# A change to a kernel

A Trainium2 kernel in raw Bass. Each change is traced through the code before it is run; then its result is given, and at the end why.

## The inputs

From the reference program:

~~~python
kernel_name = 'mk_seq_preln_d4_jaxref_r8_61da82'
~~~

The reference program's inputs, by name, type and shape:

~~~text
L0_attn_x: float32 [4, 512, 128]
L0_attn_Wq: float32 [128, 128]
L0_attn_Wk: float32 [128, 128]
L0_attn_Wv: float32 [256, 128]
L0_attn_Wg: float32 [256, 128]
L0_attn_Wgk1: float32 [32, 128]
L0_attn_Wgk2: float32 [128, 32]
L0_attn_bgk2: float32 [128]
L0_attn_Wout: float32 [128, 256]
L0_attn_rms_w: float32 [64]
L0_ffn_w_gate: float32 [16, 128]
L0_ffn_w1_e: float32 [16, 64, 128]
L0_ffn_w3_e: float32 [16, 64, 128]
L0_ffn_w2_e: float32 [16, 128, 64]
L0_ffn_w1_s: float32 [128, 128]
L0_ffn_w3_s: float32 [128, 128]
L0_ffn_w2_s: float32 [128, 128]
L1_attn_q_a: float32 [16, 128, 64]
L1_attn_q_b: float32 [16, 64, 8]
L1_attn_k_a: float32 [16, 128, 64]
L1_attn_k_b: float32 [16, 64, 8]
L1_attn_v_w: float32 [128, 128]
L1_attn_v_b: float32 [128]
L1_attn_o_w: float32 [128, 128]
L1_attn_o_b: float32 [128]
L1_ffn_up: float32 [8, 256, 128]
L1_ffn_gate: float32 [8, 256, 128]
L1_ffn_down: float32 [8, 128, 256]
L1_ffn_router: float32 [8, 128]
L1_ffn_w_up_s: float32 [256, 128]
L1_ffn_w_gate_s: float32 [256, 128]
L1_ffn_w_down_s: float32 [128, 256]
L2_attn_ln1_g: float32 [128]
L2_attn_ln1_b: float32 [128]
L2_attn_ln2_g: float32 [128]
L2_attn_ln2_b: float32 [128]
L2_attn_ca_sub_w: float32 [2, 384, 128]
L2_attn_ca_Wl_w: float32 [1, 2]
L2_attn_ca_W_w: float32 [384, 128]
L2_attn_ca_B_w: float32 [384, 128]
L2_attn_ca_sub_b: float32 [2, 384]
L2_attn_ca_Wl_b: float32 [1, 2]
L2_attn_ca_W_b: float32 [384]
L2_attn_ca_B_b: float32 [384]
L2_attn_cp_sub_w: float32 [2, 128, 128]
L2_attn_cp_Wl_w: float32 [1, 2]
L2_attn_cp_W_w: float32 [128, 128]
L2_attn_cp_B_w: float32 [128, 128]
L2_attn_cp_sub_b: float32 [2, 128]
L2_attn_cp_Wl_b: float32 [1, 2]
L2_attn_cp_W_b: float32 [128]
L2_attn_cp_B_b: float32 [128]
L2_attn_cf_sub_w: float32 [2, 512, 128]
L2_attn_cf_Wl_w: float32 [1, 2]
L2_attn_cf_W_w: float32 [512, 128]
L2_attn_cf_B_w: float32 [512, 128]
L2_attn_cf_sub_b: float32 [2, 512]
L2_attn_cf_Wl_b: float32 [1, 2]
L2_attn_cf_W_b: float32 [512]
L2_attn_cf_B_b: float32 [512]
L2_attn_cm_sub_w: float32 [2, 128, 512]
L2_attn_cm_Wl_w: float32 [1, 2]
L2_attn_cm_W_w: float32 [128, 512]
L2_attn_cm_B_w: float32 [128, 512]
L2_attn_cm_sub_b: float32 [2, 128]
L2_attn_cm_Wl_b: float32 [1, 2]
L2_attn_cm_W_b: float32 [128]
L2_attn_cm_B_b: float32 [128]
L2_ffn_w1_w: float32 [512, 128]
L2_ffn_w1_s: float32 [512]
L2_ffn_w2_w: float32 [512, 128]
L2_ffn_w2_s: float32 [512]
L2_ffn_h1_w: float32 [512, 512]
L2_ffn_h1_s: float32 [512]
L2_ffn_h2_w: float32 [512, 512]
L2_ffn_h2_s: float32 [512]
L2_ffn_w3_w: float32 [128, 512]
L2_ffn_w3_s: float32 [128]
L3_attn_Wq: float32 [1024, 128]
L3_attn_bq: float32 [1024]
L3_attn_Wk: float32 [1024, 128]
L3_attn_bk: float32 [1024]
L3_attn_Wv: float32 [1024, 128]
L3_attn_bv: float32 [1024]
L3_attn_Wo: float32 [128, 1024]
L3_attn_bo: float32 [128]
L3_ffn_wg: float32 [128, 8]
L3_ffn_w1: float32 [8, 128, 512]
L3_ffn_b1: float32 [8, 512]
L3_ffn_w2: float32 [8, 512, 128]
L3_ffn_b2: float32 [8, 128]
~~~

## The kernel

This version passes the check below. Parts that the changes do not touch are left out, as marked.

~~~python
from contextlib import ExitStack
import concourse.bass as bass
from concourse import mybir
import numpy as np
STAGES = (0, 1, 2, 3, 4, 5, 6, 7)
ALU = mybir.AluOpType
ACT = mybir.ActivationFunctionType
AX = mybir.AxisListType
F32 = mybir.dt.float32
F32R = mybir.dt.float32r
BF16 = mybir.dt.bfloat16
U32 = mybir.dt.uint32
P = 128
B, S, D = 4, 512, 128
TPC = S // P
NT = B * TPC
T = B * S
# ... lines 18 to 31 left out
        self.eng, self.sem, self.base, self.total, self.n = eng, sem, base, total, 0
# ... lines 33 to 38 left out
    def then(self, ins):
        self.did(ins)
        self.wait()
    def end(self):
        assert self.n == self.total, (self.sem, self.n, self.total)
class Shared:
    def __init__(self, nc, ctx, weights, extra):
        self.nc, self.weights, self.extra = nc, weights, extra
        self.x = ctx.enter_context(nc.sbuf_tensor("x_resid", [P, NT, D], F32))
        self.xnT = ctx.enter_context(nc.sbuf_tensor("xnT", [P, T], F32))
        self.ident = ctx.enter_context(nc.sbuf_tensor("ident", [P, P], F32))
# ... lines 50 to 54 left out
        self.wbuf = [ctx.enter_context(nc.sbuf_tensor(f"wbuf{i}", [P, width[i]], F32)) for i in range(2)]
        self.wsem = {s: ctx.enter_context(nc.semaphore(f"weights_loaded_{s}")) for s in weights}
        if 3 in weights:
            self.fields_cleared = ctx.enter_context(nc.semaphore("fields_cleared"))
            self.sorted_put = ctx.enter_context(nc.semaphore("sorted_rows_put"))
            self.sorted_stored = ctx.enter_context(nc.semaphore("sorted_y_stored"))
# ... lines 61 to 66 left out
    def sem(self, name):
        s = self.sems.enter_context(self.nc.semaphore(name))
        self.fresh.append(s)
        return s
# ... lines 71 to 76 left out
        out, at = {}, 0
        for name, rows, n in self.weights[stage][1]:
# ... lines 79 to 81 left out
    def spare(self, ctx, name, stage, n):
        order = list(self.weights)
        at = order.index(stage) + 1
# ... lines 85 to 88 left out
        return ctx.enter_context(self.nc.sbuf_tensor(name, [P, n], F32))[:, :]
    def gen(self, w):
        out, at = {}, 0
# ... lines 92 to 103 left out
        at = order.index(stage) + 1
# ... lines 105 to 107 left out
    def __init__(self, sh, ctx, tag, ps=None, src=None, keep=None, affine=None, split=False):
# ... lines 109 to 111 left out
            self.hi, self.lo = (ctx.enter_context(nc.sbuf_tensor(f"{tag}_xnT_{m}", [P, T], F32R)) for m in ("hi", "lo"))
            self.s_hi, self.s_lo = sh.sem(f"{tag}_xnT_hi_ready"), sh.sem(f"{tag}_xnT_lo_ready")
        self.sh, self.ps, self.keep, self.affine = sh, ps, keep, affine
        self.src = sh.x if src is None else src
        sb = lambda n, shape: ctx.enter_context(nc.sbuf_tensor(f"{tag}_{n}", shape, F32))
        sem = lambda n: sh.sem(f"{tag}_{n}")
# ... lines 118 to 161 left out
        cs = slice(c * S, (c + 1) * S)
# ... lines 163 to 213 left out
class SplitWeights:
    def __init__(self, sh, ctx, tag, pieces):
        self.nc, self.tag, self.pieces, self.parts = sh.nc, tag, pieces, []
        for n, piece in enumerate(pieces):
            self.parts.append([ctx.enter_context(sh.nc.sbuf_tensor(f"{tag}_w{n}_{m}", [P, piece.shape[1]], F32R))
# ... lines 219 to 228 left out
def ranks(nc, st, rank, s, before, gt, eq, parts=(0, 1, 2)):
# ... lines 230 to 251 left out
GLA_LEVELS = (64, 32, 16, 8, 4, 2, 1)
def gated_linear_attention(sh, stage, heads=4, dk=32, dv=64, rank=32, gate_norm=32.0, rms_eps=1e-5):
    nc, w, tag = sh.nc, sh.w(stage), f"s{stage}"
    E, W = heads * dv, P // TPC
# ... lines 256 to 260 left out
        sb = lambda m, shape, dt=F32: ctx.enter_context(nc.sbuf_tensor(f"{tag}_{m}", shape, dt))
        sem = lambda m: sh.sem(f"{tag}_{m}")
        bank = lambda m, n=1: ctx.enter_context(nc.psum_tensor(f"{tag}_{m}", [P, n, S], F32))
# ... lines 264 to 283 left out
        low = [m for m in GLA_LEVELS if m < W]
# ... lines 285 to 300 left out
        s_y, s_x = sem("y_ready"), sem("x_updated")
        place = {64: 0, 32: 256, 16: 384}
# ... lines 303 to 925 left out
def route_groups(nc, st, part, s, comb, before, gt, eq, small, groups=4, top_groups=2, top=4):
# ... lines 927 to 950 left out
        st.then(nc.vector.scalar_tensor_tensor(out=by_group(masked), in0=wide, scalar=-1.0, in1=by_group(masked),
                                               op0=ALU.add, op1=ALU.add))
# ... lines 953 to 955 left out
        st.then(nc.vector.scalar_tensor_tensor(out=masked, in0=rank, scalar=top - 0.5, in1=s,
                                               op0=ALU.is_lt, op1=ALU.mult))
# ... lines 958 to 962 left out
def routed_ffn(sh, stage, n_exp, f_exp, f_shared, score_func, route, part_steps):
# ... lines 964 to 969 left out
    K, LAG, DEEP = 3 * n_exp, 3, 4
    with ExitStack() as ctx:
        sb = lambda n, shape, dt=F32: ctx.enter_context(nc.sbuf_tensor(f"{tag}_{n}", shape, dt))
        sem = lambda n: sh.sem(f"{tag}_{n}")
        bank = lambda n, shape=(P, S), dt=F32: ctx.enter_context(nc.psum_tensor(f"{tag}_{n}", list(shape), dt))
        ps_gate = [bank(f"gate{i}") for i in range(2)]
        ps_up = [bank(f"up{i}") for i in range(2)]
        ps_comb = [bank(f"comb{i}") for i in range(2)]
        ps_yT = bank("yT")
        ps_route = bank("route")
        ps_combT = ps_route[:, 256:512].bitcast(BF16)
        ln = LayerNorm(sh, ctx, tag, [ps_comb[0], ps_yT], split=True)
        UPP = 2 if units % 2 == 0 else 3
# ... lines 983 to 987 left out
        hidden = sb("hidden", [P, DEEP, S])
        hid_hi, hid_lo = (sb(f"hidden_{m}", [P, DEEP, S], F32R) for m in ("hi", "lo"))
        yT = sb("yT_in_sbuf", [P, S])
# ... lines 991 to 999 left out
        before = sb("before", [P, n_exp, n_exp], BF16)
# ... lines 1001 to 1006 left out
        s_up, s_silu = sem("gate_up_ready"), sem("silu_ready")
        s_gated, s_hidden = sem("gated_done"), sem("hidden_ready")
        s_hi, s_lo = sem("hidden_hi_ready"), sem("hidden_lo_ready")
        s_down, s_yT, s_turned, s_x = sem("down_done"), sem("yT_copied"), sem("y_turned"), sem("x_updated")
# ... lines 1011 to 1099 left out
            def down(n):
                c, u = divmod(n, units)
                pe.wait_ge(s_lo, n + 1)
                if n == 0:
                    pe.wait_ge(ln.ready, B)
                if u == 0 and c >= 1:
                    pe.wait_ge(s_yT, c)
                us = slice(u % UPP * P, (u % UPP + 1) * P)
                if c == 0 and u % UPP == 0:
                    pe.wait_ge(split.s_lo, u // UPP * 3 + 3)
                w_hi, w_lo = split.parts[u // UPP * 3 + 2]
                nc.tensor.matmul(ps_yT[:, :], w_hi[:, us], hid_hi[:, n % DEEP, :], start=(u == 0), stop=False)
                nc.tensor.matmul(ps_yT[:, :], w_lo[:, us], hid_hi[:, n % DEEP, :], start=False, stop=False)
                nc.tensor.matmul(ps_yT[:, :], w_hi[:, us], hid_lo[:, n % DEEP, :], start=False,
                                 stop=(u == units - 1)).then_inc(s_down, 1)
            def turn_y(c):
                pe.wait_ge(s_yT, c + 1)
                pe.wait_ge(s_combT, min(c + 2, B))
                for i in range(TPC):
                    last = nc.tensor.transpose(ps_route[:, i * P:(i + 1) * P], yT[:, i * P:(i + 1) * P],
                                               sh.ident[:, :])
                last.then_inc(s_turned, 1)
# ... lines 1122 to 1152 left out
            def high(n):
                act.wait_ge(s_hidden, n + 1)
                if n >= DEEP:
                    act.wait_ge(s_down, n - DEEP + 1)
                nc.scalar.copy(hid_hi[:, n % DEEP, :], hidden[:, n % DEEP, :]).then_inc(s_hi, 1)
            def take_y(c):
                act.wait_ge(s_down, (c + 1) * units)
                if c:
                    act.wait_ge(s_turned, c)
                nc.scalar.copy(yT[:, :], ps_yT[:, :]).then_inc(s_yT, 1)
# ... lines 1163 to 1234 left out
def sorted_ffn(sh, stage, n_exp=8, f_exp=256, f_shared=256):
# ... lines 1236 to 1238 left out
    J, WIDE, RING = SORT_TILES, 3 * f_exp, 6
    EARLY = B - 1
    n_each = n_exp * TPC
    with ExitStack() as ctx:
        sb = lambda m, shape, dt=F32: ctx.enter_context(nc.sbuf_tensor(f"{tag}_{m}", shape, dt))
        sem = lambda m: sh.sem(f"{tag}_{m}")
        bank = lambda m: ctx.enter_context(nc.psum_tensor(f"{tag}_ps_{m}", [P, S], F32))
        ps_t = [bank(f"turned{i}") for i in range(2)]
        ps_gu = [bank(f"gate_up{i}") for i in range(2)]
        ps_h = [bank(f"hidden{i}") for i in range(2)]
        ps_route, ps_y = bank("route"), bank("y")
# ... lines 1250 to 1253 left out
        before = sb("before", [P, n_exp, n_exp])
# ... lines 1255 to 1261 left out
        top, best = sb("top", [P, TPC]), sb("best", [P, TPC])
# ... lines 1263 to 1272 left out
        rows, rowsT = sb("rows", [P, RING, D + 1]), sb("rowsT", [P, 3, P])
        place_i = sb("place_int", [P, J], U32)
# ... lines 1275 to 1277 left out
        back = sb("back", [P, NT, D])
# ... lines 1279 to 1283 left out
        s_up, s_silu, s_hid = sem("shared_gate_up_ready"), sem("shared_silu_ready"), sem("shared_hidden_ready")
        s_sdown, s_x = sem("shared_down_done"), sem("x_updated")
        s_rows = [sem(f"rows_loaded{i}") for i in range(RING)]
        s_turn, s_rowsT, s_gu = sem("rows_transposed"), sem("rowsT_ready"), sem("gate_up_ready")
        s_esilu, s_hide, s_hturn, s_hidT = sem("silu_ready"), sem("hidden_ready"), sem("hidden_transposed"), sem("hiddenT_ready")
        s_down, s_y, s_placed, s_out = sem("down_done"), sem("y_ready"), sem("places_ready"), sh.sorted_stored
# ... lines 1290 to 1293 left out
        def ps_count(c):
# ... lines 1295 to 1345 left out
        def _(pe):
# ... lines 1347 to 1353 left out
            def count(c):
# ... lines 1355 to 1431 left out
            def down(j):
                pe.wait_ge(s_hidT, j + 1)
                if j >= 2:
                    pe.wait_ge(s_y, j - 1)
                else:
                    pe.wait_ge(*((s_idx, B), (s_x, EARLY))[j])
                for f in range(n_f):
                    w_f = w["experts"][:, 2 * f_exp + f * P:]
                    last = nc.tensor.matmul(ps_out[j % 2][:, 0:D], hidT[:, j % 2, f * P:(f + 1) * P],
                                            w_f[:, bass.ds(at[j], D)], start=(f == 0), stop=(f == n_f - 1))
                last.then_inc(s_down, 1)
# ... lines 1443 to 1595 left out
def ternary_ffn(sh, stage, hid=512):
    nc, w, tag = sh.nc, sh.w(stage), f"s{stage}"
    n = hid // P
    with ExitStack() as ctx:
        sb = lambda m, shape, dt=F32: ctx.enter_context(nc.sbuf_tensor(f"{tag}_{m}", shape, dt))
        sem = lambda m: sh.sem(f"{tag}_{m}")
        bank = lambda m, shape=(P, S): ctx.enter_context(nc.psum_tensor(f"{tag}_{m}", list(shape), F32))
        ps_a = [bank(f"a{i}") for i in range(2)]
        ps_b = [bank(f"b{i}") for i in range(2)]
        ps_y = [bank(f"y{i}", (P, TPC, D)) for i in range(2)]
        ps_t = [bank(f"t{i}") for i in range(2)]
# ... lines 1607 to 1615 left out
        s_up, s_silu, s_h0 = sem("gate_up_ready"), sem("silu_ready"), sem("h0_ready")
        s_p1, s_h1, s_p2, s_h2 = sem("h1_summed"), sem("h1_ready"), sem("h2_summed"), sem("h2_ready")
        hi, lo = ([sb(f"h{i}_{m}", [P, n, S], F32R) for i in range(2)] for m in ("hi", "lo"))
        s_hi, s_lo = ([sem(f"h{i}_{m}_ready") for i in range(2)] for m in ("hi", "lo"))
        s_y, s_x = sem("y_summed"), sem("x_updated")
# ... lines 1621 to 1657 left out
        def _(pe):
# ... lines 1659 to 1663 left out
            for c in range(B):
# ... lines 1665 to 1701 left out
                for k in range(n):
                    pe.wait_ge(s_h2, c * n + k + 1)
                    for i in range(TPC):
                        last = nc.tensor.matmul(ps_y[0][:, i, :], h2[:, k, i * P:(i + 1) * P], w3s[:, k, :],
                                                start=(k == 0 and i == 0), stop=(k == n - 1),
                                                skip_group_check=True)
# ... lines 1708 to 1732 left out
        def _(dve):
# ... lines 1734 to 1743 left out
            def high(i, k):
                nc.vector.tensor_copy(hi[i][:, k, :], (h0, h1)[i][:, k, :]).then_inc(s_hi[i], 1)
# ... lines 1746 to 1810 left out
def causal_attention(sh, stage, ctx, ln, probs, p1, p2, po, pm, wst, qk_bias, s_wst, wv, wo, v_bias, o_bias, scale,
                     before_scalar, before_vector, before_tensor, norm_gpsimd, after_norm_gpsimd, hs=None, extra=None, later_scalar=None, out_ready=None):
    nc, tag = sh.nc, f"s{stage}"
    SLOTS = 3
    sb = lambda m, shape, dt=F32: ctx.enter_context(nc.sbuf_tensor(f"{tag}_{m}", shape, dt))
    sem = lambda m: sh.sem(f"{tag}_{m}")
    stacks = [sb("q_stack", [P, SLOTS, S], F32R), sb("k_stack", [P, SLOTS, S], F32R)]
    low = sb("low_rows_hi", [P, 2, S], F32R)
# ... lines 1819 to 1837 left out
    s_oT, s_oTs, s_y, s_x = sem("o_transposed"), sem("oT_in_sbuf"), sem("y_ready"), sem("x_updated")
# ... lines 1839 to 2005 left out
    def _(act):
        before_scalar(act)
        act.wait_ge(s_setup, SETUP)
        for item in plan:
# ... lines 2010 to 2019 left out
            elif item[0] == "exp_done":
# ... lines 2021 to 2029 left out
                else:
                    half = slice((r - 4) * S, (r - 3) * S)
# ... lines 2032 to 2124 left out
def low_rank_attention(sh, stage):
    nc, w, tag = sh.nc, sh.w(stage), f"s{stage}"
    R = 64
    with ExitStack() as ctx:
        bank = lambda m, shape=(P, S): ctx.enter_context(nc.psum_tensor(f"{tag}_{m}", list(shape), F32))
# ... lines 2130 to 2132 left out
        wst = [ctx.enter_context(nc.sbuf_tensor(f"{tag}_w_stacked_{m}", [P, 2, H8, 4, HD8], F32R)) for m in ("hi", "lo")]
        s_zero, s_prod, s_whi, s_wlo = (sh.sem(f"{tag}_{m}") for m in ("w_cleared", "factors_multiplied", "weff_hi_ready",
# ... lines 2135 to 2176 left out
def generated_attention(sh, stage):
    nc, w, tag = sh.nc, sh.w(stage), f"s{stage}"
    width = sum(n for _, n in L2_SEGMENTS)
    with ExitStack() as ctx:
        bank = lambda m, shape=(P, S): ctx.enter_context(nc.psum_tensor(f"{tag}_{m}", list(shape), F32))
        sem = lambda m: sh.sem(f"{tag}_{m}")
# ... lines 2183 to 2187 left out
        s_zero, s_whi, s_wst = sem("w_cleared"), sem("w_stacked_hi_ready"), sem("w_stacked_lo_ready")
# ... lines 2189 to 2192 left out
        wst = [ctx.enter_context(nc.sbuf_tensor(f"{tag}_w_stacked_{m}", [P, 2, H8, 4, HD8], F32R)) for m in ("hi", "lo")]
# ... lines 2194 to 2268 left out
        causal_attention(sh, stage, ctx, ln, probs, p1, p2, po, pm, stacked, cab[:, 0:2 * QUADS], s_wst,
                         ca[:, 2 * D:3 * D], gen["cp_w"], cab[:, 2 * QUADS:2 * QUADS + D], gen["cp_b"], HD8 ** -0.5,
                         tanh_scalar, params_vector, wait_tensor, norms_gpsimd, params_gpsimd, hs=sh.hs,
                         extra=(flat[:, 0:3 * width], sh.extra[stage], s_extra),
                         later_scalar=other_tanh_scalar, out_ready=(s_others, 2))
def generated_mlp(sh, stage, hid=512):
# ... lines 2275 to 2277 left out
    with ExitStack() as ctx:
        sb = lambda m, shape, dt=F32: ctx.enter_context(nc.sbuf_tensor(f"{tag}_{m}", shape, dt))
        sem = lambda m: sh.sem(f"{tag}_{m}")
        bank = lambda m, shape=(P, S): ctx.enter_context(nc.psum_tensor(f"{tag}_{m}", list(shape), F32))
        ps_h = [bank(f"h{i}") for i in range(4)]
        ps_y = [bank(f"y{i}", (P, TPC, D)) for i in range(2)]
        ps_t = [bank(f"t{i}") for i in range(2)]
        ln = LayerNorm(sh, ctx, tag, ps_t, src=sh.hs, affine=(w["ln2_g"], w["ln2_b"]))
        h = sb("h", [P, 4, S])
        s_h, s_gelu, s_y, s_x, s_bias = (sem("h_summed"), sem("h_ready"), sem("y_summed"), sem("x_updated"),
# ... lines 2288 to 2319 left out
        def _(act):
            act.sem_inc(s_gelu, 4)
            ln.copied(act, 0)
            for c in range(B):
                for f in range(n):
                    act.wait_ge(s_h, c * n + f + 1)
                    if f == 0:
                        act.wait_ge(s_y, 1 + c)
# ... lines 2328 to 2332 left out
        def _(dve):
# ... lines 2334 to 2339 left out
            for c in range(B):
                dve.wait_ge(s_bias, c + 1)
                dve.wait_ge(s_y, 1 + c + 1)
# ... lines 2343 to 2347 left out
        sh.hs = ctx.enter_context(nc.sbuf_tensor("hs", [P, NT, D], F32))
# ... lines 2349 to 2374 left out
def full_attention(sh, stage, heads=16, dh=64):
    nc, w, tag = sh.nc, sh.w(stage), f"s{stage}"
    PAIRS, NV = heads // 2, 2 * TPC
    SLOTS = 3
    WEIGHTS = ("wq", "wk", "wv")
    with ExitStack() as ctx:
        sb = lambda m, shape, dt=F32: ctx.enter_context(nc.sbuf_tensor(f"{tag}_{m}", shape, dt))
        sem = lambda m: sh.sem(f"{tag}_{m}")
        bank = lambda m, n=1: ctx.enter_context(nc.psum_tensor(f"{tag}_{m}", [P, n, S], F32))
# ... lines 2384 to 2388 left out
        w_hi, w_lo = ({m: sb(f"{m}_{part}", [P, heads * dh], F32R) for m in WEIGHTS} for part in ("hi", "lo"))
        x_hi, x_lo = (sb(f"xnT_{m}", [P, 2, S], F32R) for m in ("hi", "lo"))
        hi = [sb(f"{m}_hi", [P, SLOTS, S], F32R) for m in "qk"]
        lo = [sb(f"{m}_lo", [P, SLOTS, S], F32R) for m in "qk"]
# ... lines 2393 to 2404 left out
        s_whi, s_wlo = sem("w_hi_ready"), sem("w_lo_ready")
# ... lines 2406 to 2413 left out
        s_y, s_x, s_bias = sem("y_summed"), sem("x_updated"), sem("o_bias_added")
# ... lines 2415 to 2442 left out
        def _(pool):
            def add_bias(c):
# ... lines 2445 to 2447 left out
                nc.gpsimd.tensor_tensor(sh.x[:, ts, :], sh.x[:, ts, :],
                                        bo[:, :].unsqueeze(1).broadcast_to([P, TPC, D]), ALU.add).then_inc(s_bias, 1)
            def low_weights(k):
                m, half = chunks[k]
                at = slice(half * S, (half + 1) * S)
                pool.wait_ge(s_whi, k + 1)
                nc.gpsimd.tensor_tensor(w_lo[m][:, at], w[m][:, at], w_hi[m][:, at].bitcast(F32),
                                        ALU.subtract).then_inc(s_wlo, 1)
# ... lines 2456 to 2463 left out
            pool.wait_ge(s_wlo, len(chunks))
            for g in range(B * PAIRS):
                c, n = divmod(g, PAIRS)
                for half in range(2):
                    if half == 1 and n == 0 and c + 1 < B:
                        ln.rstd_of(pool, c + 1)
                    pool.wait_ge(s_exp, TPC * g + 2 * half + 2)
                    if half == 0 and g:
                        pool.wait_ge(s_acc, g)
                    nc.gpsimd.tensor_tensor(added[half], probs[:, g % 2, 2 * half, :, :],
                                            probs[:, g % 2, 2 * half + 1, :, :], ALU.add).then_inc(s_added, 1)
# ... lines 2475 to 2482 left out
        def _(pe):
# ... lines 2484 to 2493 left out
            for item in plan:
# ... lines 2495 to 2497 left out
                elif what == "proj":
# ... lines 2499 to 2502 left out
                    pe.wait_ge(s_wlo, split_at[m, n * P // S])
# ... lines 2504 to 2506 left out
                elif what == "v":
                    _, c, u = item
                    i, half = divmod(u, 2)
                    ps = odd_bank(item)
                    pe.wait_ge(s_wlo, split_at["wv", half])
                    pe.wait_ge(s_xlo, c + 1)
                    rows, at = slice(i * P, (i + 1) * P), slice(half * S, (half + 1) * S)
                    split_product(ps, (x_hi[:, c % 2, rows], x_lo[:, c % 2, rows]),
                                  (w_hi["wv"][:, at], w_lo["wv"][:, at])).then_inc(s_v, 1)
# ... lines 2516 to 2528 left out
                elif what == "maxT":
# ... lines 2530 to 2532 left out
                    nc.tensor.transpose(ps[:, 0:P], negmax[:, g % 2, :, :].rearrange("p x r -> p (x r)"),
                                        sh.ident[:, :]).then_inc(s_maxT, 1)
# ... lines 2535 to 2579 left out
                elif what == "out":
# ... lines 2581 to 2586 left out
                    last.then_inc(s_y, 1)
        @block.scalar
        def _(act):
            act.wait_ge(sh.wsem[stage], 16)
            for m, half in chunks:
                at = slice(half * S, (half + 1) * S)
                nc.scalar.copy(w_hi[m][:, at], w[m][:, at]).then_inc(s_whi, 1)
            for item in plan:
                what = item[0]
                if what == "ln":
                    c = item[1]
                    act.wait_ge(ln.s_T, c + 1)
                    nc.scalar.copy(x_hi[:, c % 2, :], pj[fills[item] % 2]).then_inc(s_xhi, 1)
# ... lines 2600 to 2614 left out
                elif what == "v":
                    _, c, u = item
                    i, half = divmod(u, 2)
# ... lines 2618 to 2620 left out
                    nc.scalar.copy(v[:, c % 2, i, half * S:(half + 1) * S], pj[fills[item] % 2]).then_inc(s_vs, 1)
# ... lines 2622 to 2629 left out
        def _(dve):
            for item in plan:
# ... lines 2632 to 2634 left out
                elif what == "ln":
                    c = item[1]
                    dve.wait_ge(s_xhi, c + 1)
                    nc.vector.tensor_tensor(x_lo[:, c % 2, :], pj[fills[item] % 2], x_hi[:, c % 2, :].bitcast(F32),
                                            ALU.subtract).then_inc(s_xlo, 1)
                elif what == "scaled":
# ... lines 2641 to 2644 left out
                    if item[1] == 0:
# ... lines 2646 to 2648 left out
                        nc.vector.tensor_copy(pick[:, :], any_of[:, :].broadcast_to([P, P])).then_inc(s_const, 1)
# ... lines 2650 to 2653 left out
                elif what == "proj":
# ... lines 2655 to 2657 left out
                    nc.vector.scalar_tensor_tensor(out=lo[k][:, g % SLOTS, :], in0=pj[fills[item] % 2],
                                                   scalar=w["b" + "qk"[k]][:, n:n + 1],
                                                   in1=hi[k][:, g % SLOTS, :].bitcast(F32),
                                                   op0=ALU.add, op1=ALU.subtract).then_inc(s_lo, 1)
# ... lines 2662 to 2676 left out
                elif what == "norm":
                    g = item[1]
                    c, n = divmod(g, PAIRS)
                    dve.wait_ge(s_pv, g + 1)
                    dve.wait_ge(s_rec, TPC * (g + 1))
                    if c and n == 0:
                        dve.wait_ge(s_y, TPC * c)
                    nc.vector.tensor_tensor(oT[:, n, :], po, recip[:, :], ALU.mult).then_inc(s_norm, 1)
                elif what == "out":
                    _, c, i = item
                    t = c * TPC + i
                    dve.wait_ge(s_y, t + 1)
# ... lines 2689 to 2700 stand in the diff
        sb = lambda m, shape, dt=F32: ctx.enter_context(nc.sbuf_tensor(f"{tag}_{m}", shape, dt))
        sem = lambda m: sh.sem(f"{tag}_{m}")
        bank = lambda m: ctx.enter_context(nc.psum_tensor(f"{tag}_{m}", [P, S], F32))
# ... lines 2704 to 2710 stand in the diff
        xn = sb("xn", [P, NT, ROW])
        ln = LayerNorm(sh, ctx, tag, ps_t, keep=xn[:, :, 0:D])
        token_i = sb("token_int", [P, NT], mybir.dt.int32)
        slot_i = sb("slot_int", [P, n_slot], mybir.dt.int32)
        slot = sb("slot", [P, n_slot])
        slot_first = sb("first_slots", [P, n_exp])
        second = sb("second_choice", [P, n_exp, n_slot])
        place = sb("place", [P, 2, n_slot])
        place_i = sb("place_int", [P, 2, n_slot], U32)
        tri = sb("tri", [P, P], BF16)
        ones = sb("ones", [P, P], BF16)
        before = sb("before", [P, n_exp, n_exp])
        base = sb("slot_base", [P, n_exp])
        spare_i = sb("spare_int", [P, U], mybir.dt.int32)
        spare = sb("spare", [P, U])
        probs = sb("probs", [P, NT, n_exp])
# ... lines 2727 to 2730 left out
        chosen = sb("chosen", [P, NT, top, n_exp], BF16)
        slot_of = sb("slot_in_expert", [P, NT, top, n_exp])
        run = sb("counts_so_far", [P, top, n_exp])
        limit = sb("slot_limit", [P, n_exp])
        kept, picked = sb("kept", [P, NT, n_exp]), sb("picked", [P, NT, n_exp])
        weighted = sb("weighted", [P, NT, top, n_exp])
        gate = sb("gate", [P, U])
        total = sb("gate_sum", [P, NT])
        valid = sb("valid", [P, U])
# ... lines 2740 to 2752 stand in the diff
        s_logits, s_less, s_exp, s_chosen, s_count = (sem("logits_ready"), sem("logits_less_max"), sem("exp_done"),
                                                      sem("choices_ready"), sem("counts_ready"))
        s_route, s_idx, s_second = sem("route_steps"), sem("first_idx_ready"), sem("second_idx_ready")
        s_put, s_rows, s_turn, s_rowsT = sem("rows_put"), [sem(f"rows_loaded{i}") for i in range(3)], sem("rows_transposed"), sem("rowsT_ready")
        s_up, s_hidden, s_down, s_y = sem("up_done"), sem("hidden_ready"), sem("down_done"), sem("y_ready")
        s_out, s_x = [sem(f"y_stored{i}") for i in range(2)], sem("x_steps")
        s_back = [sem(f"rows_back{i}") for i in range(U // GROUP)]
        groups = [k * B + c for c in range(B) for k in range(top)]
        block = ctx.enter_context(nc.Block())
# ... lines 2762 to 2771 stand in the diff
                    sp.wait_ge(s_turn, e - 2)
                    sp.wait_ge(s_placed, e - 2)
                sp.dma_start(rows[:, e % 3, :, :], disp[e * cap:(e + 1) * cap].rearrange(
                    "(t p) d -> p t d", p=P)).then_inc(s_rows[e % 3], 16)
            for half in s_out:
                sp.wait_ge(half, 16 * n_slot * n_exp // 2)
            for g in groups:
                at = g * GROUP
                sp.dma_start(back[:, at:at + GROUP, :], outs[at * P:(at + GROUP) * P].rearrange(
                    "(t p) d -> p t d", p=P)).then_inc(s_back[g], 16)
        @block.gpsimd
        def _(pool):
# ... lines 2784 to 2787 left out
            nc.gpsimd.iota(spare_i[:, :], pattern=[[P, U]], base=slots, channel_multiplier=1).then_inc(s_const, 1)
            nc.gpsimd.iota(token_i[:, :], pattern=[[P, NT]], base=0, channel_multiplier=1).then_inc(s_number, 1)
            nc.gpsimd.iota(slot_i[:, :], pattern=[[P, n_slot]], base=0, channel_multiplier=1).then_inc(s_number, 1)
# ... lines 2791 to 2797 left out
            def put(u):
                nc.gpsimd.indirect_dma_start(disp, bass.IndirectOffsetOnAxis(ap=idx[:, u:u + 1], axis=0),
# ... lines 2800 to 2805 left out
            pool.wait_ge(s_second, 1)
            for t in range(NT):
                put(NT + t)
            for e in range(n_exp):
                pool.wait_ge(s_placed, e + 1)
                pool.wait_ge(s_y, e + 1)
                for i in range(n_slot):
                    nc.gpsimd.indirect_dma_start(outs, bass.IndirectOffsetOnAxis(ap=place_i[:, e % 2, i:i + 1], axis=0),
                                                 y[:, e % 2, i, :], None).then_inc(s_out[e % 2], 16)
        @block.tensor
        def _(pe):
            pe.wait_ge(sh.wsem[stage], 16)
            def route(c):
                logits = ps_route[c % 2][:, 0:TPC * n_exp].rearrange("p (t e) -> p t e", t=TPC)
                pe.wait_ge(ln.ready, c + 1)
                if c >= 2:
                    pe.wait_ge(s_less, c - 1)
                for i, t in enumerate(range(c * TPC, (c + 1) * TPC)):
                    last = nc.tensor.matmul(logits[:, i, :], sh.xnT[:, t * P:(t + 1) * P], w["wg"],
                                            start=True, stop=True)
                last.then_inc(s_logits, 1)
            def count(c):
# ... lines 2828 to 2844 left out
            for c in range(1, B):
                ln.turned(pe, c)
                route(c)
                count(c - 1)
            count(B - 1)
            def turn(e):
                pe.wait_ge(s_rows[e % 3], 16 * (e // 3 + 1))
                if e >= 2:
                    pe.wait_ge(s_rowsT, e - 1)
                for i in range(n_slot):
                    last = nc.tensor.transpose(ps_t[e % 2][:, i * P:(i + 1) * P], rows[:, e % 3, i, 0:D], sh.ident[:, :])
                last.then_inc(s_turn, 1)
            def up(e):
                pe.wait_ge(s_rowsT, e + 1)
                for f in range(n_up):
# ... lines 2860 to 2888 stand in the diff
            for c in range(B):
                ln.copied(act, c)
# ... lines 2891 to 2908 stand in the diff
            wide = lambda a: a.unsqueeze(2).broadcast_to([P, a.shape[1], n_exp])
            every = lambda a, n: a.unsqueeze(1).broadcast_to([P, n] + list(a.shape[1:]))
            def less_max(c):
                dve.wait_ge(s_logits, c + 1)
                ts = slice(c * TPC, (c + 1) * TPC)
                logits = ps_route[c % 2][:, 0:TPC * n_exp].rearrange("p (t e) -> p t e", t=TPC)
                st.then(nc.vector.tensor_reduce(stat[:, ts], logits, AX.X, ALU.max))
                nc.vector.tensor_tensor(probs[:, ts, :], logits, wide(stat[:, ts]), ALU.subtract).then_inc(s_less, 1)
            def choose(c):
                ts = slice(c * TPC, (c + 1) * TPC)
# ... lines 2919 to 2951 left out
            for e in range(n_exp):
                nc.vector.memset(base[:, e:e + 1], float(e * cap)).then_inc(s_base, 1)
                nc.vector.memset(run[:, 0, e:e + 1], float(e * cap)).then_inc(s_base, 1)
                nc.vector.memset(limit[:, e:e + 1], float((e + 1) * cap) - 0.5).then_inc(s_base, 1)
# ... lines 2956 to 2979 left out
            keep(slice(0, NT), 1).then_inc(s_second, 1)
            dve.wait_ge(s_second, 1)
            by_choice = lambda a: a.rearrange("p (k t) -> p t k", k=top)
            st.then(nc.vector.tensor_tensor(weighted[:, :, :, :], chosen[:, :, :, :],
                                            probs[:, :, :].unsqueeze(2).broadcast_to([P, NT, top, n_exp]), ALU.mult))
# ... lines 2985 to 2987 left out
            for k in range(top):
# ... lines 2989 to 2992 left out
            st.then(nc.vector.tensor_tensor(slot_first[:, :], run[:, 0, :], base[:, :], ALU.subtract))
            st.end()
            at = Steps(dve, s_place, 0, 2 + n_exp)
            n_first = slot_first[:, :].unsqueeze(2).broadcast_to([P, n_exp, n_slot])
# ... lines 2997 to 3013 stand in the diff
                    dve.wait_ge(s_back[u // GROUP], 16)
                if u >= NT:
                    dve.wait_ge(s_x, n - GROUP + 1)
                nc.vector.scalar_tensor_tensor(out=sh.x[:, u % NT, :], in0=back[:, u, :], scalar=gate[:, u:u + 1],
                                               in1=sh.x[:, u % NT, :], op0=ALU.mult, op1=ALU.add).then_inc(s_x, 1)
ROUTE_DISPATCH_STEPS = 96
def program(nc, x_in, weights, extra, out):
    with ExitStack() as ctx:
        sh = Shared(nc, ctx, weights, extra)
        sem = lambda n: ctx.enter_context(nc.semaphore(n))
        s_x, s_zero, s_id, s_half, s_out = (sem("x_loaded"), sem("ident_cleared"), sem("ident_made"),
# ... lines 3025 to 3041 left out
        for stage in weights:
            RUN[stage](sh, stage)
            sh.stage_over()
        with nc.Block() as block:
            @block.sync
            def _(sp):
                for c in range(B):
                    sp.dma_start(out[c].rearrange("(t p) d -> p t d", p=P),
                                 sh.x[:, c * TPC:(c + 1) * TPC, :]).then_inc(s_out, 16)
                sp.wait_ge(s_out, 16 * B)
# ... lines 3052 to 3075 left out
def _rows(v):
    import numpy as np
    return np.broadcast_to(v.reshape(1, -1), (P, v.size))
def _layout(stage, a):
    import numpy as np
    cat = lambda *parts: np.concatenate(parts, axis=1)
# ... lines 3082 to 3085 left out
    if stage == 1:
        down = cat(_fold(_t(a["w2_s"])), _fold(a["w2_e"].transpose(0, 2, 1).reshape(-1, D)))
# ... lines 3088 to 3098 left out
    if stage == 4:
# ... lines 3100 to 3110 left out
        mix = cat(*[_rows(a[f"{m}_Wl_{p}"]) for m in ("ca", "cp", "cf", "cm") for p in "wb"])
        return [("sub0", column("0")), ("a", mix)] + \
            [(f"ln{i}_{p}", _col(a[f"ln{i}_{p}"])) for i in (1, 2) for p in "gb"] + \
            [("extra", cat(column("1"), column("W"), column("B")))]
    if stage == 6:
        return [("wq", _t(a["Wq"])), ("wk", _t(a["Wk"])), ("wv", _t(a["Wv"])),
                ("wo", _fold(_t(a["Wo"]))), ("bq", _col(a["bq"])), ("bk", _col(a["bk"])),
# ... lines 3118 to 3125 stand in the diff
                ("w2_s", _col(a["w2_s"])), ("h1_s", _col(a["h1_s"])), ("h2_s", _col(a["h2_s"])),
                ("w3_s", _rows(a["w3_s"]))]
_NAMES = ["L0_attn", "L0_ffn", "L1_attn", "L1_ffn", "L2_attn", "L2_ffn", "L3_attn", "L3_ffn"]
def kernel(**inputs):
# ... lines 3130 to 3133 left out
    arrays, weights = {"x_in": np.ascontiguousarray(inputs["L0_attn_x"])}, {}
    x_in = nc.dram_tensor("x_in", [B, S, D], F32, kind="ExternalInput").ap()
    extra = {}
    for stage in STAGES:
# ... lines 3138 to 3140 left out
        if parts[-1][0] == "extra":
            late = np.ascontiguousarray(parts.pop()[1])
            arrays[f"extra{stage}"] = late
            extra[stage] = nc.dram_tensor(f"extra{stage}", list(late.shape), F32, kind="ExternalInput").ap()
        packed = np.zeros((P, sum(v.shape[1] for _, v in parts)), np.float32)
        at, table = 0, []
# ... lines 3147 to 3151 left out
        weights[stage] = (nc.dram_tensor(f"w{stage}", list(packed.shape), F32, kind="ExternalInput").ap(), table)
# ... lines 3153 to 3155 left out
~~~

## The check

Each version is built for the chip and then run in the instruction-level simulator with its race detector on. The run must end, and the outputs must be finite and agree with the reference within bounds. A version can fail by a data race, a semaphore race, a deadlock, NaN or inf, wrong values, a read of memory that it has not written, or a refusal by the build. The simulator fills memory that was never written with NaN and refuses most reads of bytes that still belong to an earlier tile.

## Change 1, to the kernel above

~~~diff
--- before.py
+++ after.py
@@ -2689,12 +2689,12 @@
                     dve.wait_ge(s_bias, c + 1)
                     nc.vector.tensor_tensor(sh.x[:, t, :], sh.x[:, t, :], pj[fills[item] % 2][:, 0:D],
                                             ALU.add).then_inc(s_x, 1)
-def dispatched_ffn(sh, stage, n_exp=8, hid=512, top=2):
+def dispatched_ffn(sh, stage, n_exp=8, f_all=512, top=2):
     nc, w, tag = sh.nc, sh.w(stage), f"s{stage}"
     cap = top * (-(-T // n_exp))
     slots = n_exp * cap
     U = top * NT
-    n_up, n_slot = hid // P, cap // P
+    n_up, n_slot = f_all // P, cap // P
     assert cap == S
     GROUP, K16 = 4, top * n_exp
     with ExitStack() as ctx:
@@ -2704,7 +2704,8 @@
         ps_t = [bank(f"turned{i}") for i in range(2)]
         ps_up = [bank(f"up{i}") for i in range(2)]
         ps_y = [bank(f"y{i}") for i in range(2)]
-        ps_route, ps_count = [bank("route"), ps_up[0]], [bank("count"), ps_up[1]]
+        ps_turned_y = [bank("route"), bank("count")]
+        ps_route, ps_count = [ps_turned_y[0], ps_up[0]], [ps_turned_y[1], ps_up[1]]
         ROW = D + 1
         disp, outs = sh.disp, sh.outs
         assert slots == SLOTS7
@@ -2740,13 +2741,26 @@
         where = sb("where", [P, U])
         idx = sb("idx", [P, U], U32)
         rows = sb("rows", [P, 3, n_slot, ROW])
-        rowsT = sb("rowsT", [P, 2, S])
-        hidden = sb("hidden", [P, 2, n_up, S])
+        DEEP = 2 * n_up
+        rowsT = [sb(f"rowsT_{m}", [P, 2, S], F32R) for m in ("hi", "lo")]
+        hidden = sb("hidden", [P, 2, S])
+        hid = [sb(f"hidden_{m}", [P, DEEP, S], F32R) for m in ("hi", "lo")]
+        yT = sb("yT", [P, S])
         y = sb("y", [P, 2, n_slot, D])
-        back = sb("back", [P, U, D])
-        w1, w2 = sb("w1", [P, n_exp * hid]), sb("w2", [P, n_exp * hid])
-        b2 = sb("b2", [P, n_exp * D])
-        s_w1, s_w2 = sem("w1_loaded"), sem("w2_b2_loaded")
+        w_cols = n_exp * f_all
+        w_lo, w_hi = sb("w_lo", [P, 2 * w_cols], F32R), sb("w_hi", [P, 2 * w_cols], F32R)
+        w_chunks = 2 * w_cols // S
+        own = sh.weights[stage][0].shape[1]
+        whole = [sh.wbuf[(list(sh.weights).index(stage) + 1) % 2][:, 0:w_cols],
+                 sh.wbuf[list(sh.weights).index(stage) % 2][:, own:own + w_cols]]
+        back = whole[1].rearrange("p (u d) -> p u d", d=D)
+        def whole_chunk(k):
+            half, at = divmod(k * S, w_cols)
+            return whole[half][:, at:at + S]
+        s_w = [sem("w1_loaded"), sem("w2_loaded")]
+        s_whi, s_wlo = sem("w_hi_ready"), sem("w_lo_ready")
+        s_rhi, s_hhi, s_hlo, s_yT, s_yturn = (sem("rowsT_hi_ready"), sem("hidden_hi_ready"), sem("hidden_lo_ready"),
+                                              sem("yT_ready"), sem("y_transposed"))
         s_const = sem("constants_made")
         s_number, s_place, s_placed = sem("numbers_made"), sem("place_steps"), sem("places_ready")
         s_before, s_base = sem("before_made"), sem("base_made")
@@ -2762,10 +2776,9 @@
         @block.sync
         def _(sp):
             sh.load_next(sp, stage)
-            n = n_exp * hid
-            sp.dma_start(w1[:, :], sh.extra[stage][:, 0:n]).then_inc(s_w1, 16)
-            sp.dma_start(w2[:, :], sh.extra[stage][:, n:2 * n]).then_inc(s_w2, 16)
-            sp.dma_start(b2[:, :], sh.extra[stage][:, 2 * n:]).then_inc(s_w2, 16)
+            for k in range(2):
+                sp.dma_start(whole[k],
+                             sh.extra[stage][:, k * w_cols:(k + 1) * w_cols]).then_inc(s_w[k], 16)
             sp.wait_ge(s_put, 16 * U)
             for e in range(n_exp):
                 if e >= 3:
@@ -2860,29 +2873,42 @@
                     m = e * n_up + f
                     if m >= 2:
                         pe.wait_ge(s_hidden, m - 1)
-                    nc.tensor.matmul(ps_up[m % 2][:, :], w1[:, m * P:(m + 1) * P], rowsT[:, e % 2, :],
-                                     start=True, stop=True).then_inc(s_up, 1)
+                    at = slice(m * P, (m + 1) * P)
+                    nc.tensor.matmul(ps_up[m % 2][:, :], w_hi[:, at], rowsT[0][:, e % 2, :], start=True, stop=False)
+                    nc.tensor.matmul(ps_up[m % 2][:, :], w_lo[:, at], rowsT[0][:, e % 2, :], start=False, stop=False)
+                    nc.tensor.matmul(ps_up[m % 2][:, :], w_hi[:, at], rowsT[1][:, e % 2, :], start=False,
+                                     stop=True).then_inc(s_up, 1)
             def down(e):
-                pe.wait_ge(s_hidden, (e + 1) * n_up)
+                if e >= 2:
+                    pe.wait_ge(s_yT, e - 1)
+                for f in range(n_up):
+                    m = e * n_up + f
+                    pe.wait_ge(s_hlo, m + 1)
+                    at = slice(w_cols + m * P, w_cols + (m + 1) * P)
+                    nc.tensor.matmul(ps_y[e % 2][:, :], w_hi[:, at], hid[0][:, m % DEEP, :], start=(f == 0), stop=False)
+                    nc.tensor.matmul(ps_y[e % 2][:, :], w_lo[:, at], hid[0][:, m % DEEP, :], start=False, stop=False)
+                    last = nc.tensor.matmul(ps_y[e % 2][:, :], w_hi[:, at], hid[1][:, m % DEEP, :], start=False,
+                                            stop=(f == n_up - 1))
+                last.then_inc(s_down, 1)
+            def turn_y(e):
+                pe.wait_ge(s_yT, e + 1)
                 if e >= 2:
                     pe.wait_ge(s_y, e - 1)
                 for i in range(n_slot):
-                    for f in range(n_up):
-                        m = e * n_up + f
-                        last = nc.tensor.matmul(ps_y[e % 2][:, i * P:(i + 1) * P], hidden[:, e % 2, f, i * P:(i + 1) * P],
-                                                w2[:, m * D:(m + 1) * D], start=(f == 0 and i == 0),
-                                                stop=(f == n_up - 1), skip_group_check=True)
-                last.then_inc(s_down, 1)
+                    last = nc.tensor.transpose(ps_turned_y[e % 2][:, i * P:(i + 1) * P], yT[:, i * P:(i + 1) * P],
+                                               sh.ident[:, :])
+                last.then_inc(s_yturn, 1)
             turn(0)
-            pe.wait_ge(s_w1, 16)
-            pe.wait_ge(s_w2, 32)
-            for e in range(n_exp):
-                up(e)
+            pe.wait_ge(s_wlo, w_chunks)
+            for e in range(n_exp + 2):
+                if e < n_exp:
+                    up(e)
                 if e + 1 < n_exp:
                     turn(e + 1)
-                if e >= 1:
+                if e >= 2:
+                    turn_y(e - 2)
+                if 1 <= e <= n_exp:
                     down(e - 1)
-            down(n_exp - 1)
         @block.scalar
         def _(act):
             act.wait_ge(sh.wsem[stage], 16)
@@ -2891,18 +2917,31 @@
                 act.wait_ge(s_less, c + 1)
                 mine = probs[:, c * TPC:(c + 1) * TPC, :]
                 nc.scalar.activation(mine, mine, ACT.Exp).then_inc(s_exp, 1)
-            for e in range(n_exp):
+            for k in range(w_chunks):
+                act.wait_ge(s_w[2 * k // w_chunks], 16)
+                nc.scalar.copy(w_hi[:, k * S:(k + 1) * S], whole_chunk(k)).then_inc(s_whi, 1)
+            def rows_high(e):
                 act.wait_ge(s_turn, e + 1)
                 if e >= 2:
                     act.wait_ge(s_up, (e - 1) * n_up)
-                nc.scalar.copy(rowsT[:, e % 2, :], ps_t[e % 2][:, :]).then_inc(s_rowsT, 1)
+                nc.scalar.copy(rowsT[0][:, e % 2, :], ps_t[e % 2][:, :]).then_inc(s_rhi, 1)
+            def high(m):
+                if m >= DEEP:
+                    act.wait_ge(s_down, (m - DEEP) // n_up + 1)
+                act.wait_ge(s_hidden, m + 1)
+                nc.scalar.copy(hid[0][:, m % DEEP, :], hidden[:, m % 2, :]).then_inc(s_hhi, 1)
+            rows_high(0)
+            for e in range(n_exp):
                 for f in range(n_up):
                     m = e * n_up + f
                     act.wait_ge(s_up, m + 1)
-                    if e >= 2 and f == 0:
-                        act.wait_ge(s_down, e - 1)
-                    nc.scalar.activation(hidden[:, e % 2, f, :], ps_up[m % 2][:, :], ACT.Relu,
+                    if m >= 2:
+                        act.wait_ge(s_hlo, m - 1)
+                    nc.scalar.activation(hidden[:, m % 2, :], ps_up[m % 2][:, :], ACT.Relu,
                                          bias=w["b1"][:, m:m + 1]).then_inc(s_hidden, 1)
+                    if f == n_up - 1 and e + 1 < n_exp:
+                        rows_high(e + 1)
+                    high(m)
         @block.vector
         def _(dve):
             st = Steps(dve, s_route, 0, ROUTE_DISPATCH_STEPS)
@@ -2997,17 +3036,48 @@
             at.then(nc.vector.tensor_tensor(second[:, :, :], slot[:, :].unsqueeze(1).broadcast_to([P, n_exp, n_slot]),
                                             n_first, ALU.is_ge))
             at.then(nc.vector.tensor_scalar(second[:, :, :], second[:, :, :], float(T), None, ALU.mult))
-            dve.wait_ge(s_w2, 32)
-            for e in range(n_exp):
+            for k in range(w_chunks):
+                dve.wait_ge(s_whi, k + 1)
+                cs = slice(k * S, (k + 1) * S)
+                nc.vector.tensor_tensor(w_lo[:, cs], whole_chunk(k), w_hi[:, cs].bitcast(F32),
+                                        ALU.subtract).then_inc(s_wlo, 1)
+            def rows_low(e):
+                dve.wait_ge(s_rhi, e + 1)
+                nc.vector.tensor_tensor(rowsT[1][:, e % 2, :], ps_t[e % 2][:, :], rowsT[0][:, e % 2, :].bitcast(F32),
+                                        ALU.subtract).then_inc(s_rowsT, 1)
+            def low(m):
+                dve.wait_ge(s_hhi, m + 1)
+                nc.vector.tensor_tensor(hid[1][:, m % DEEP, :], hidden[:, m % 2, :], hid[0][:, m % DEEP, :].bitcast(F32),
+                                        ALU.subtract).then_inc(s_hlo, 1)
+            def place_of(e):
                 dve.wait_ge(s_rows[e % 3], 16 * (e // 3 + 1))
                 if e >= 2:
                     dve.wait_ge(s_out[e % 2], 16 * n_slot * (e // 2))
                 at.then(nc.vector.tensor_tensor(place[:, e % 2, :], rows[:, e % 3, :, D], second[:, e, :], ALU.add))
                 nc.vector.tensor_copy(place_i[:, e % 2, :], place[:, e % 2, :]).then_inc(s_placed, 1)
+            def take_yT(e):
                 dve.wait_ge(s_down, e + 1)
-                nc.vector.tensor_tensor(y[:, e % 2, :, :], ps_y[e % 2][:, :].rearrange("p (t d) -> p t d", t=n_slot),
-                                        b2[:, e * D:(e + 1) * D].unsqueeze(1).broadcast_to([P, n_slot, D]),
-                                        ALU.add).then_inc(s_y, 1)
+                if e:
+                    dve.wait_ge(s_yturn, e)
+                nc.vector.tensor_scalar(yT[:, :], ps_y[e % 2][:, :], w["b2"][:, e:e + 1], None,
+                                        ALU.add).then_inc(s_yT, 1)
+            def take_y(e):
+                dve.wait_ge(s_yturn, e + 1)
+                nc.vector.tensor_copy(y[:, e % 2, :, :], ps_turned_y[e % 2][:, :].rearrange(
+                    "p (t d) -> p t d", t=n_slot)).then_inc(s_y, 1)
+            rows_low(0)
+            for e in range(n_exp + 2):
+                if e < n_exp:
+                    place_of(e)
+                    for f in range(n_up - 1):
+                        low(e * n_up + f)
+                    if e + 1 < n_exp:
+                        rows_low(e + 1)
+                    low(e * n_up + n_up - 1)
+                if e >= 2:
+                    take_y(e - 2)
+                if 1 <= e <= n_exp:
+                    take_yT(e - 1)
             at.end()
             for n, u in enumerate(g * GROUP + i for g in groups for i in range(GROUP)):
                 if u % GROUP == 0:
@@ -3118,8 +3188,8 @@
                 ("bv", _col(a["bv"])), ("bo", _rows(a["bo"]))]
     if stage == 7:
         down = a["w2"].reshape(8, 4, P, D).transpose(2, 0, 1, 3).reshape(P, -1)
-        return [("wg", a["wg"]), ("b1", a["b1"].reshape(-1, P).T),
-                ("extra", cat(a["w1"].transpose(1, 0, 2).reshape(D, -1), down, _rows(a["b2"])))]
+        return [("wg", a["wg"]), ("b1", a["b1"].reshape(-1, P).T), ("b2", a["b2"].T),
+                ("extra", cat(a["w1"].transpose(1, 0, 2).reshape(D, -1), down))]
     if stage == 5:
         return [("w1", _t(a["w1_w"])), ("w2", _t(a["w2_w"])), ("h1", _fold(_t(a["h1_w"]))),
                 ("h2", _fold(_t(a["h2_w"]))), ("w3", _fold(_t(a["w3_w"]))), ("w1_s", _col(a["w1_s"])),
~~~

### Trace

1. Hunks in order.
   - Signature: `hid` becomes `f_all`, so `n_up = 4`, and with `cap = 512`, `n_slot = 4`.
   - Banks: `ps_turned_y` names the route and count banks.
   - Buffers: `rowsT` and `hid` become hi/lo F32R pairs. `hidden` shrinks to two slots, `yT` is new, and `w_lo`/`w_hi` are `[P, 8192]`. `whole` and `back` alias `wbuf`. New semaphores are `s_w`, `s_whi`, `s_wlo`, `s_rhi`, `s_hhi`, `s_hlo`, `s_yT`, `s_yturn`.
   - SP: two weight loads replace three.
   - PE: three-term `up`, three-term transposed `down`, and a new `turn_y`, in a loop of `n_exp + 2` trips.
   - ACT: `w_hi` chunks, `rows_high`, and `high` beside the Relu.
   - DVE: `w_lo` chunks, `rows_low`, `low`, `place_of`, `take_yT`, `take_y`, in a loop of `n_exp + 2` trips.
   - Layout: `b2` moves from broadcast rows to a column `[128, 8]`, and `extra` loses it.

2. Weight split. `w_cols = 8*512 = 4096` and `w_chunks = 8192/512 = 16`. `divmod(k*S, w_cols)` gives half 0 for k = 0..7 and half 1 for k = 8..15. `act.wait_ge(s_w[2 * k // w_chunks], 16)` picks the same half. DVE waits `s_whi >= k+1` and PE waits `s_wlo >= 16`. The counts agree, and each `s_w` has one DMA.

3. Aliasing. `whole[0]` lies in the other stage parity's buffer, and `whole[1]` starts at `own`, after this stage's packed weights. Stage 6 has four 1024-column matrices, so `wbuf[0]` has at least 4096 columns. The five matrices of stage 5 have 512+512+2048+2048+512 = 5632 columns, above `own + 4096` for `own = 8+32+8 = 48`. Could the loads into `back` overwrite `whole[1]` before it is read? They follow both `s_out` waits. Those follow `s_y`, then `s_yturn`, and PE issued those transposes only after `s_wlo >= 16`. That chain closes the question. The lines of `Shared` that set widths and hand out spare space are left out.

4. Space. Removed: w1, w2 and back at 16 KiB each, b2 at 4, rowsT at 4, hidden at 16, which is 72 KiB. Added: 64 + 8 + 4 + 32 + 2 = 110 KiB. Growth is 38 KiB. The full total needs left-out tensors and widths, so it cannot be formed.

5. Math of `down`. The chunk at `w_cols + m*128` holds w2 with hidden units on partitions and D as columns. With `lhsT = w_hi`, `lhsT.T @ hid` gives `[D, tokens]`. The bias `w["b2"][:, e:e+1]` is per partition D, which fits. `turn_y` restores token rows. `start=(f == 0)` on only the first product opens one group per bank. The Trainium skill's page on PSUM says a first_mm matmul clears the whole 2 KiB bank in its quadrants; one group at a time occupies each `ps_y` bank, so nothing else is disturbed.

6. First trip, e = 0. PE runs turn(0), giving `s_turn = 1`. ACT `rows_high(0)` gives `s_rhi = 1`, and DVE `rows_low(0)` gives `s_rowsT = 1`. `up(0)` issues m = 0 and 1, then m = 2 waits `s_hidden >= 1`. ACT Relu m = 2 waits `s_hlo >= 1`, which DVE low(0) gives after `place_of(0)`. After Relu m = 3, `rows_high(1)` waits `s_turn >= 2`. PE reaches turn(1) once `up(0)` is issued, and that needs `s_hidden >= 2`. DVE `rows_low(1)` comes after low(2), whose `s_hhi >= 3` precedes `rows_high(1)` on ACT. This trip advances.

7. Trip e = 1. `place_of(1)` has no `s_out` wait. DVE does low(4..6), `rows_low(2)`, low(7), then `take_yT(0)` on `s_down >= 1`. PE `down(0)` needs `s_hlo` 1 to 4 only, already met, so `s_down = 1` and then `s_yT = 1`. No `take_y` runs, since `if e >= 2` is false. At the end of this DVE trip `s_y = 0`.

8. DVE trip e = 2. The first call is `place_of(2)`. It waits `s_rows[2] >= 16`, which the unguarded third load gives. Then `dve.wait_ge(s_out[e % 2], 16 * n_slot * (e // 2))` needs `s_out[0] >= 16*4*1 = 64`. Who raises `s_out[0]`? The Pool loop raises it for expert 0 with four scatters, each of 16. Before them stands `pool.wait_ge(s_y, e + 1)`, that is `s_y >= 1`.

9. Who raises `s_y`? In the new code only `take_y` does, through `.then_inc(s_y, 1)`. The first call, `take_y(0)`, sits in this same DVE trip e = 2, after `place_of(2)` and the low calls. DVE cannot pass its own wait to reach it. Pool waits for `s_y`, DVE waits for `s_out[0]`, and `s_out[0]` waits for Pool. In the removed code, the y addition for expert e ended trip e, so `s_y = 2` held before the placement of expert 2.

10. Could `s_out[0]` hold surplus increments? SP waits `16 * n_slot * n_exp // 2 = 256` on each half, and the Pool loop gives 4 experts times 64 = 256. The printed count is exact, with no surplus. The same holds for PE: `s_y >= e - 1` in `turn_y(2)` expects one increment per expert. No pre-increment of either semaphore is printed.

11. Do the other engines offer a way round? PE at e = 2 can run `turn_y(0)`, since `s_yT = 1`, giving `s_yturn = 1`. That feeds only `take_y(0)` and `take_yT(1)`, both behind the blocked DVE wait. ACT Relu m = 10 needs `s_hlo >= 9`, meaning low(8), also behind the wait. PE `up(2)` passes m = 10 on `s_hidden >= 9` and m = 11 on `s_hidden >= 10`. PE then issues turn(3), `turn_y(0)` and `down(1)`, and stops in `up(3)`. Everything stops.

12. Other places. `hid` reuse at m = 8 waits `s_down >= 1`, which `down(0)` provides. `yT` reuse at expert 1 waits `s_yturn >= 1`. `Steps(dve, s_place, 0, 2 + n_exp)` still has two early steps plus eight placements. `up(0)` on the former routing banks follows turn(0), whose rows come after `s_put` and `s_second`. None of these fails before the stall.

13. Weighing. The SBUF total is a possible but unformed risk. The cycle of `place_of(2)`, Pool's expert 0 scatter and `take_y(0)` depends on no timing and is met on every schedule. The forecast is a deadlock in the third DVE trip of stage 7.

Verdict before the run: it deadlocks (chance of passing: 3 in 100).

### Result

The version deadlocked.

~~~text
DeadlockException: Deadlock detected!
simulate(): machine quiescent with 14 timeline(s) still parked — deadlock:
  Core 0: DVE waits for PL, PL waits for DVE.
  Core 0: DVE is stuck at I-19953 (TensorTensor, kernel.py:3056): s7_y_stored0 (Sem188) is 0 and must be >= 64. PL I-18763 (DMACopy, kernel.py:2826) would add 16, but comes 1 instruction after I-18762, where PL is stuck; 15 more instructions would add to it.
  Core 0: PL is stuck at I-18762 (RegisterMove, just before kernel.py:2826): s7_y_ready (Sem187) is 0 and must be >= 
~~~

## Trying a fix

Steps 8 and 9 found this fault: DVE is parked on `s7_y_stored0` at 0 of 64 and PL on `s7_y_ready`, whose needed value is cut off. One repair is to run `take_y(e - 2)` ahead of `place_of(e)`, keeping the `s_out` wait that guards the reused slot.

~~~diff
--- before.py
+++ after.py
@@ -3068,4 +3068,6 @@
             rows_low(0)
             for e in range(n_exp + 2):
+                if e >= 2:
+                    take_y(e - 2)
                 if e < n_exp:
                     place_of(e)
@@ -3075,6 +3077,4 @@
                         rows_low(e + 1)
                     low(e * n_up + n_up - 1)
-                if e >= 2:
-                    take_y(e - 2)
                 if 1 <= e <= n_exp:
                     take_yT(e - 1)
~~~

`turn_y(e - 2)` needs only results of DVE trip e - 1: `up(e)` stops at `s_hidden >= 4e + 2`, which needs `s_hlo >= 4e`. So `take_y` can finish first. Its `y` slot was freed by the `s_out` wait of `place_of(e - 2)`. All counts stay the same. The remaining risk is a race or wrong value that the deadlock hid, in the aliased buffers or the split weights; the traced guards there look complete. Chance of passing: 88 in 100.

The patched version passed the check.

The passing run confirms the reordering: the third DVE trip completes and no race or wrong value appears behind the deadlock. The patched version was not run on a chip. The patch cures the fault and keeps every wait. The order above is one repair, not the only one. In the patched order, from e = 2 DVE takes up `place_of(e)` and `low` only after `turn_y(e - 2)`, and `place_of(e)` then waits for the scatters that `take_y(e - 2)` has just released. No other printed place needs mending.

## Why change 1 failed

The rule comes from the code: each engine passes its waits in program order, so an engine must not wait for an event that its own later instruction has to cause. Before the change, the y addition ended its own trip, which kept the same wait reachable. A chip would hang too; the Trainium skill's page on debugging hangs lists unsatisfiable waits as a cause (not run).

The trace in hindsight. The forecast was right, and steps 8 and 9 decided it. The message agrees with step 10: 16 scatters of 16 each make 256. Step 4 left the SBUF total open because tensors are left out; the version was built and ran, which settles it. Step 3 left the widths of `Shared` unseen, and the patched version keeps that aliasing and passes. The trace named no second fault, and the run of the patched version showed none.

To carry over. When a software pipeline moves a consumer step to a later trip, recheck every wait that depends on its result, buffer-reuse waits included: the event awaited must not depend on an instruction that now comes later on the waiting engine. Either the consumer step runs before that wait, or each ring is made deep enough for the added lag.
